# A change to a kernel

A Trainium2 kernel in Tile for eight cores. Each change is traced through the code before it is run; then its result is given, and at the end why.

## The inputs

From the reference program:

~~~python
kernel_name = 'mk_sandwich_d1_jaxref_r4_b2c2d7'
_drawn_inputs = setup_float32
def setup_float32(seed: int=0):
    np.random.seed(seed)
    _w = jnp.asarray
    def _L0_attn_setup():
        import jax, jax.numpy as jnp
        import numpy as np
        import math
        B, T, D = (4, 1024, 512)
        H = 16
        HD = D // H
        L = 64
        K_TOP = 4
        key = jax.random.key(0)
        ks = jax.random.split(key, 10)
        lim = 1.0 / math.sqrt(D)
        u = lambda k, shape: jax.random.uniform(k, shape, jnp.float32, -lim, lim)
        return {'hidden_states': jax.random.normal(ks[0], (B, T, D), jnp.float32), 'Wq': u(ks[1], (D, D)), 'bq': u(ks[2], (D,)), 'Wk': u(ks[3], (D, D)), 'bk': u(ks[4], (D,)), 'Wv': u(ks[5], (D, D)), 'bv': u(ks[6], (D,)), 'Wo': u(ks[7], (D, D)), 'bo': u(ks[8], (D,)), 'latent_keys': jax.random.normal(ks[9], (L, D), jnp.float32) * 0.1}
    _L0_attn_in = _L0_attn_setup()
    def _L0_ffn_setup():
        import jax, jax.numpy as jnp
        import numpy as np
        D_MODEL = 512
        D_EXPERT = 2048
        EPS = 1e-08
        def ternary_quant(w):
            scale = jnp.mean(jnp.abs(w)) + EPS
            q = jnp.clip(jnp.round(w / scale), -1.0, 1.0) * scale
            return w + jax.lax.stop_gradient(q - w)
        key = jax.random.key(0)
        k_x, k_up, k_gate, k_down = jax.random.split(key, 4)
        std_in = 1.0 / np.sqrt(D_MODEL)
        std_exp = 1.0 / np.sqrt(D_EXPERT)
        return {'x': jax.random.normal(k_x, (4, 512, D_MODEL), dtype=jnp.float32), 'W_up': jax.random.normal(k_up, (D_EXPERT, D_MODEL), dtype=jnp.float32) * std_in, 'W_gate': jax.random.normal(k_gate, (D_EXPERT, D_MODEL), dtype=jnp.float32) * std_in, 'W_down': jax.random.normal(k_down, (D_MODEL, D_EXPERT), dtype=jnp.float32) * std_exp}
    _L0_ffn_in = _L0_ffn_setup()
    _d = {'L0_attn_hidden_states': _L0_attn_in['hidden_states'], 'L0_attn_Wq': _L0_attn_in['Wq'], 'L0_attn_bq': _L0_attn_in['bq'], 'L0_attn_Wk': _L0_attn_in['Wk'], 'L0_attn_bk': _L0_attn_in['bk'], 'L0_attn_Wv': _L0_attn_in['Wv'], 'L0_attn_bv': _L0_attn_in['bv'], 'L0_attn_Wo': _L0_attn_in['Wo'], 'L0_attn_bo': _L0_attn_in['bo'], 'L0_attn_latent_keys': _L0_attn_in['latent_keys'], 'L0_ffn_W_up': _L0_ffn_in['W_up'], 'L0_ffn_W_gate': _L0_ffn_in['W_gate'], 'L0_ffn_W_down': _L0_ffn_in['W_down']}
    _x0 = _d['L0_attn_hidden_states']
    _d['L0_attn_hidden_states'] = jax.random.normal(jax.random.fold_in(jax.random.key(0), 1), (2, 2048, 512), dtype=_x0.dtype)
    del _x0
    return _d
def setup_float32(seed=0):
    import zlib
    import numpy as np
    out = dict(_drawn_inputs(seed))
    spreads = {}
    factors = {'L0_attn_bq': 3.303}
    for name, (base, spread) in spreads.items():
        noise = np.random.default_rng([zlib.crc32(name.encode()), seed]).standard_normal(out[name].shape)
        drawn = base * np.exp(spread * noise) if base else spread * noise
        out[name] = jnp.asarray(drawn.astype(out[name].dtype))
    for name, factor in factors.items():
        out[name] = (out[name] * factor).astype(out[name].dtype)
    return out
def setup_inputs():
    return {k: jnp.asarray(v).astype(jnp.bfloat16) for k, v in setup_float32(0).items()}
~~~

## The kernel

This version passes the check below.

~~~python
from concourse import mybir
from concourse.masks import make_identity
A = mybir.AluOpType
AF = mybir.ActivationFunctionType
ET = mybir.EngineType
BF = mybir.dt.bfloat16
F32 = mybir.dt.float32
X = mybir.AxisListType.X
SCALE = 32.0 ** -0.5
ALL = [list(range(8))]
NT = 4
PEC = 0.066
VERBOSE = True
FILL = False
WARM_TO = 12.0
def input_shard_spec():
    s = ("core_a", "core_b", "hbm")
    return {
        "L0_attn_hidden_states": (None, s, None),
        "L0_ffn_W_up": (s, None),
        "L0_ffn_W_gate": (s, None),
        "L0_ffn_W_down": (None, s),
    }
class Buf:
    def __init__(self, name, shape, dt, tag=None, bufs=1, space="sb"):
        self.name, self.shape, self.dt, self.tag, self.bufs, self.space = name, shape, dt, tag, bufs, space
        self.tile, self.users, self.left, self.free_at = None, 0, 0, 0.0
    def __getitem__(self, k):
        return self.tile[k]
class Node:
    __slots__ = ("engs", "fn", "reads", "writes", "prio", "deps", "succ", "nd", "ready", "idx", "eng", "start", "end",
                 "allocs", "bufs", "tail", "floor", "tab", "cols")
class Graph:
    LAT = 0.16
    def __init__(self):
        self.nodes, self.lastw, self.readers = [], {}, {}
    def add(self, engs, fn, reads=(), writes=(), prio=0, tail=None, floor=0.0, tab=None, cols=0):
        n = Node()
        n.engs, n.fn, n.prio, n.idx = engs, fn, prio, len(self.nodes)
        n.reads, n.writes, n.tail, n.floor, n.tab, n.cols = reads, writes, tail, floor, tab, cols
        deps = set()
        for k in reads:
            if k in self.lastw:
                deps.add(self.lastw[k])
        for k in writes:
            if k in self.lastw:
                deps.add(self.lastw[k])
            deps.update(self.readers.get(k, ()))
        deps.discard(n)
        for k in reads:
            self.readers.setdefault(k, []).append(n)
        for k in writes:
            self.lastw[k] = n
            self.readers[k] = []
        n.deps, n.succ, n.nd, n.ready = deps, [], len(deps), floor
        for d in deps:
            d.succ.append(n)
        n.bufs = {(k[0] if isinstance(k, tuple) else k) for k in (*reads, *writes)}
        n.bufs = [b for b in n.bufs if isinstance(b, Buf) and b.tag]
        n.allocs = []
        for b in n.bufs:
            b.users += 1
        self.nodes.append(n)
        return n
    TICK, WARM, FAST, COLD = 3.41, 3060, 0.066, 0.1067
    def pe_cost(self, s, cols, ticks):
        c = 0.0
        while cols > 0:
            k = int((s + c) // self.TICK)
            per = (self.FAST if ticks.get(k - 1, 0) >= self.WARM else self.COLD) / 128
            room = (k + 1) * self.TICK - (s + c) + 1e-6
            take = min(cols, room / per)
            cols -= take
            c += take * per
        return c
    def pe_book(self, s, cols, ticks):
        while cols > 0:
            k = int(s // self.TICK)
            per = (self.FAST if ticks.get(k - 1, 0) >= self.WARM else self.COLD) / 128
            room = (k + 1) * self.TICK - s + 1e-6
            take = min(cols, room / per)
            ticks[k] = ticks.get(k, 0) + take
            cols -= take
            s += take * per
    def schedule(self, filler=None, warm_from=0.0, warm_to=0.0):
        free, slots, held, ticks, tab = {}, {}, set(), {}, None
        for n in self.nodes:
            for b in n.bufs:
                b.left = b.users
                slots.setdefault(b.tag, [0.0] * b.bufs)
        pending = [n for n in self.nodes if n.nd == 0]
        order = []
        while pending:
            best = None
            for n in pending:
                need = {}
                r = n.ready
                ok = True
                for b in n.bufs:
                    if b not in held:
                        need[b.tag] = need.get(b.tag, 0) + 1
                for tag, c in need.items():
                    fs = sorted(slots[tag])
                    if len(fs) < c:
                        ok = False
                        break
                    r = max(r, fs[c - 1])
                if not ok:
                    continue
                mine = None
                for e, c in n.engs.items():
                    p = n.prio[0 if e == "PE" else 1] if isinstance(n.prio, tuple) else n.prio
                    s = max(r, free.get(e, 0.0))
                    if e == "ACT" and n.tab and n.tab != tab:
                        s = max(r, free.get(e, 0.0) + 1.3)
                    if e == "PE":
                        c = self.pe_cost(s, n.cols, ticks)
                    if mine is None or s + c < mine[0][2]:
                        mine = ((s, p, s + c, n.idx), n, e, s, c)
                if best is None or self.better(mine[0], best[0]):
                    best = mine
            assert best is not None, "schedule is stuck: " + str([n.idx for n in pending])
            _, n, e, s, c = best
            if e == "PE":
                f0 = max(free.get(e, 0.0), warm_from)
                gap = min(s, warm_to) - f0 - 0.1
                if filler is not None and gap > 0.1:
                    per = self.pe_cost(f0, 128, ticks)
                    k = int(gap / per)
                    if k:
                        f = Node()
                        f.idx, f.eng, f.start, f.end, f.bufs = n.idx, "PE", f0, f0 + k * per, []
                        f.fn = lambda e, k=k: filler(k)
                        self.pe_book(f0, 128 * k, ticks)
                        order.append(f)
                c = self.pe_cost(s, n.cols, ticks)
                self.pe_book(s, n.cols, ticks)
            if e == "ACT" and n.tab:
                tab = n.tab
            n.eng, n.start, n.end = e, s, s + c
            free[e] = n.end
            pending.remove(n)
            order.append(n)
            vis = n.end + (n.tail if n.tail is not None else self.LAT + (0.06 if e == "PE" else 0.0))
            for b in n.bufs:
                if b not in held:
                    held.add(b)
                    slots[b.tag].remove(min(slots[b.tag]))
                b.free_at = max(b.free_at, vis)
                b.left -= 1
                if b.left == 0:
                    slots[b.tag].append(b.free_at)
            for m in n.succ:
                lat = 0.0 if (m.engs.keys() == {"PE"} and e == "PE") else vis - n.end
                m.ready = max(m.ready, n.end + lat)
                m.nd -= 1
                if m.nd == 0:
                    pending.append(m)
        return sorted(order, key=lambda n: (n.start, n.idx))
    @staticmethod
    def better(a, b):
        if a[0] < b[0] - 0.02:
            return True
        if a[0] > b[0] + 0.02:
            return False
        return a[1:] < b[1:]
def kernel(tc, ins, outs):
    nc = tc.nc
    out = outs[0] if isinstance(outs, (list, tuple)) else outs
    x_in = ins["L0_attn_hidden_states"]
    mm = nc.tensor.matmul
    ENG = {"DVE": nc.vector, "ACT": nc.scalar, "POOL": nc.gpsimd}
    g = Graph()
    consts = []
    def const(name, shape, dt):
        b = Buf(name, shape, dt)
        consts.append(b)
        return b
    def work(name, shape, dt, bufs=2, tag=None):
        return Buf(name, shape, dt, tag=tag or name, bufs=bufs)
    def bank(name, tag, bufs, dt=F32):
        return Buf(name, [128, 512] if dt == F32 else [128, 1024], dt, tag=tag, bufs=bufs, space="ps")
    xt = const("xt", [128, NT, 512], BF)
    wraw = const("wraw", [128, 3, 1024], BF)
    awt = const("awt", [128, 3, 4, 512], BF)
    aw = [const(f"aw{i}", [128, 4, 512], BF) for i in range(3)]
    lat = const("lat", [128, 512], BF)
    bqp = const("bqp", [128, 512], BF)
    bop = const("bop", [128, 512], BF)
    bo1 = const("bo1", [1, 512], BF)
    bvc = const("bvc", [128, 4], BF)
    small = const("small", [128, 3], F32)
    smallall = const("smallall", [128, 8, 3], F32)
    qs = [const(f"qs{i}", [128, 1024], BF) for i in range(3)]
    wT = const("wT", [128, 3, 1024], BF)
    wall = [const(f"wall{i}", [128, 8, 1024], BF) for i in range(3)]
    gath = [const(f"gath{i}", [128, 8, 512], BF) for i in range(NT)]
    y_out = [const(f"yo{i}", [128, 512], BF) for i in range(NT)]
    x1s = [const(f"x1_{i}", [128, 512], BF) for i in range(NT)]
    x2T = [const(f"x2T{i}", [128, 4, 128], BF) for i in range(NT)]
    ident = const("ident", [128, 128], BF)
    onesf = const("onesf", [128, 128], F32)
    onesb = const("onesb", [128, 128], BF)
    mhalf = const("mhalf", [128, 1], F32)
    lbd = const("lbd", [128, 4, 4, 64], BF)
    lv = const("lv", [128, 8, 128], BF)
    sc = const("sc", [128, 3], F32)
    c192 = const("c192", [128, 1], F32)
    inv = const("inv", [128, 3], F32)
    epsc = const("epsc", [128, 1], F32)
    def evac(dst, src, reads, writes, prio, cols, bf):
        def fn(e):
            d, s = dst(), src()
            if e == "ACT":
                nc.scalar.copy(d, s)
            else:
                nc.vector.tensor_copy(d, s)
        per = cols / 0.96e3 * (0.5 if bf else 1.0)
        g.add({"ACT": 0.05 + cols / 1.2e3, "DVE": 0.065 + per}, fn, reads, writes, prio)
    def dve(cost, fn, reads, writes, prio):
        g.add({"DVE": cost}, lambda e: fn(), reads, writes, prio)
    def act(cost, fn, reads, writes, prio, tab=None):
        g.add({"ACT": cost}, lambda e: fn(), reads, writes, prio, tab=tab)
    def pool(cost, fn, reads, writes, prio):
        g.add({"POOL": cost}, lambda e: fn(), reads, writes, prio)
    def pe(cols, fn, reads, writes, prio):
        g.add({"PE": cols / 128 * PEC}, lambda e: fn(), reads, writes, prio, cols=cols)
    nload = [0]
    def load(nbytes, fn, writes):
        nload[0] += 1
        g.add({"DMA": max(0.38, nbytes / 330e3)}, lambda e: fn(), (), writes, -100 + nload[0], tail=1.0, floor=1.2)
    def load_x(t):
        b, h = divmod(t, 2)
        load(131072, lambda: nc.sync.dma_start(out=xt[:, t, :], in_=x_in[b, h * 128:(h + 1) * 128, :]), [(xt, t)])
    def load_aw(i, lo, hi):
        nm = ("L0_attn_Wq", "L0_attn_Wv", "L0_attn_Wo")[i]
        load(131072 * (hi - lo), lambda: nc.sync.dma_start(
            out=aw[i][:, lo:hi, :], in_=ins[nm].rearrange("(t p) d -> p t d", p=128)[:, lo:hi, :]),
            [(aw[i], o) for o in range(lo, hi)])
    def load_w(i):
        nm = ("L0_ffn_W_up", "L0_ffn_W_gate", "L0_ffn_W_down")[i]
        t = 4 if i == 2 else 2
        load(262144, lambda: nc.sync.dma_start(out=wraw[:, i, :].rearrange("p (t d) -> p t d", t=t),
                                               in_=ins[nm].rearrange("(t p) d -> p t d", p=128)), [(wraw, i)])
    def load_lat(hf):
        load(65536, lambda: nc.sync.dma_start(out=lat[hf * 64:(hf + 1) * 64, :], in_=ins["L0_attn_latent_keys"][:, :]),
             [(lat, hf)])
    load_x(0)
    load_w(0)
    load_w(1)
    load_w(2)
    load_aw(0, 0, 2)
    load_aw(0, 2, 4)
    load_lat(0)
    load_x(1)
    load(1024, lambda: nc.sync.dma_start(out=bqp[0:1, :], in_=ins["L0_attn_bq"].rearrange("(o d) -> o d", o=1)), [(bqp, "r")])
    load_aw(1, 0, 4)
    load_lat(1)
    load_aw(2, 0, 4)
    load(1024, lambda: nc.sync.dma_start(out=bo1[:], in_=ins["L0_attn_bo"].rearrange("(o d) -> o d", o=1)), [bo1])
    load(1024, lambda: nc.sync.dma_start(out=bvc[:], in_=ins["L0_attn_bv"].rearrange("(t p) -> p t", p=128)), [bvc])
    load_x(2)
    load_x(3)
    def aw_transposes(i, prio):
        for oo in range(2):
            ps = bank(f"psw{i}{oo}", "ug", 3, BF)
            def fn(o2, oo=oo, ps=ps):
                o = oo * 2 + o2
                for k in range(4):
                    nc.tensor.transpose(ps[:, k * 256 + o2 * 128:k * 256 + o2 * 128 + 128],
                                        aw[i][:, o, k * 128:(k + 1) * 128], ident[:])
            for o2 in range(2):
                pe(512, lambda o2=o2, fn=fn: fn(o2), [(aw[i], oo * 2 + o2), ident], [(ps, o2)], prio)
            evac(lambda oo=oo: awt[:, i, :, oo * 256:oo * 256 + 256],
                 lambda ps=ps: ps[:].rearrange("p (k d) -> p k d", k=4),
                 [(ps, 0), (ps, 1)], [(awt, i, oo)], prio, 1024, True)
    AWT = lambda i: [(awt, i, 0), (awt, i, 1)]
    def latents(prio):
        ps = bank("pslat", "ug", 3, BF)
        def fn():
            for k in range(4):
                nc.tensor.transpose(ps[:, k * 64:(k + 1) * 64], lat[0:64, k * 128:(k + 1) * 128], ident[0:64, 0:64])
        pe(512, fn, [(lat, 0), ident], [ps], prio)
        for j in range(4):
            dve(0.2, lambda j=j: nc.vector.tensor_copy(
                lbd[32 * j:32 * j + 32, :, j, :], ps[32 * j:32 * j + 32, 0:256].rearrange("p (g l) -> p g l", g=4)),
                [ps, (lbd, "z")], [(lbd, j)], prio)
        for p in range(2):
            for q in range(2):
                pool(0.23, lambda p=p, q=q: nc.gpsimd.tensor_copy(
                    lv[64 * p:64 * p + 64, q::2, (2 * q + p) * 32:(2 * q + p + 1) * 32],
                    lat[64 * p:64 * p + 64, :].rearrange("l (m j d) -> l m j d", m=4, j=4)[:, :, 2 * q + p, :]),
                    [(lat, p), (lv, "z")], [(lv, p, q)], prio + 1)
    LBD = [(lbd, j) for j in range(4)]
    LV = [(lv, p, q) for p in range(2) for q in range(2)]
    def bias_row(prio):
        ps = bank("psbias", "ug", 3)
        def fn():
            for k in range(4):
                mm(ps[0:1, :], bvc[:, k:k + 1], awt[:, 2, k, :], start=(k == 0), stop=(k == 3))
        pe(2600, fn, AWT(2) + [bvc], [ps], prio)
        dve(0.6, lambda: nc.vector.tensor_tensor(bop[0:1, :], ps[0:1, :], bo1[:], A.add), [ps, bo1, (bop, "z")], [(bop, "r")], prio)
    def ffn_weights(cc, prio):
        def bcast(i):
            cc.remote_dma_broadcast_einops(wall[i][:], qs[i][:], remote_sem=cc.sems[1 + i], repeat="R p f -> S p R f")
            cc.wait_inc(cc.sems[1 + i], 16, acquire=[wall[i][:]])
        def bsmall():
            cc.remote_dma_broadcast_einops(smallall[:], small[:], remote_sem=cc.sems[0], repeat="R p f -> S p R f")
            cc.wait_inc(cc.sems[0], 16, acquire=[smallall[:]])
        for i in range(3):
            def fn(e, i=i):
                if e == "ACT":
                    nc.scalar.activation(qs[i][:], wraw[:, i, :], AF.Abs, accum_out=small[:, i:i + 1])
                else:
                    nc.vector.tensor_reduce(small[:, i:i + 1], wraw[:, i, :], X, A.add, apply_absolute_value=True)
            g.add({"ACT": 1.04} if i != 1 else {"DVE": 1.135}, fn, [(wraw, i)], [(small, i), qs[i]], -2)
        g.add({"POOL": 0.06}, lambda e: bsmall(), [(small, 0), (small, 1), (small, 2)], [smallall], -2, tail=4.3)
        for i in range(3):
            ps = bank(f"pswf{i}", "ug", 3, BF)
            def tr(h, i=i, ps=ps):
                for j in range(4 * h, 4 * h + 4):
                    if i < 2:
                        m, k = divmod(j, 4)
                        src = wraw[:, m, i * 512 + k * 128:i * 512 + (k + 1) * 128]
                    else:
                        et, dt_ = divmod(j, 4)
                        src = wraw[:, 2, dt_ * 256 + et * 128:dt_ * 256 + (et + 1) * 128]
                    nc.tensor.transpose(ps[:, j * 128:(j + 1) * 128], src, ident[:])
            for h in range(2):
                pe(512, lambda h=h, tr=tr: tr(h), [(wraw, h if i < 2 else 2), ident], [(ps, h)], prio)
            evac(lambda i=i: wT[:, i, :], lambda ps=ps: ps[:], [(ps, 0), (ps, 1)], [(wT, i, 0), (wT, i, 1)], prio, 1024, True)
        pss = bank("pss", "mm", 2)
        pe(400, lambda: mm(pss[:, 0:24], onesf[:], smallall[:].rearrange("p r f -> p (r f)"), start=True, stop=True),
           [smallall, onesf], [pss], -2)
        def fsc():
            nc.vector.tensor_reduce(sc[:], pss[:, 0:24].rearrange("p (r f) -> p f r", r=8), X, A.add)
        dve(0.1, fsc, [pss], [sc], -2)
        dve(0.07, lambda: nc.vector.tensor_scalar(sc[:], sc[:], 2.0 ** -20, 1e-8, A.mult, A.add), [sc], [sc], -2)
        dve(0.09, lambda: nc.vector.reciprocal(inv[:], sc[:]), [sc], [inv], -2)
        for i in range(3):
            for h in range(2):
                m = h if i < 2 else 2
                lo, hi = h * 512, (h + 1) * 512
                c1 = lambda i=i, lo=lo, hi=hi: wT[:, i, lo:hi]
                def fq1(e, c1=c1, m=m):
                    if e == "ACT":
                        nc.scalar.activation(c1(), c1(), AF.Identity, scale=inv[:, m:m + 1], bias=c192[:])
                    else:
                        nc.vector.tensor_scalar(c1(), c1(), inv[:, m:m + 1], 192.0, A.mult, A.add)
                g.add({"ACT": 0.66, "DVE": 0.26}, fq1, [(wT, i, h), inv, c192], [(wT, i, h)], -2)
                dve(0.2, lambda c1=c1: nc.vector.tensor_scalar(c1(), c1(), 191.0, 193.0, A.max, A.min),
                    [(wT, i, h)], [(wT, i, h)], -2)
                def fq3(e, c1=c1, i=i, lo=lo, hi=hi):
                    ENG[e].tensor_scalar(qs[i][:, lo:hi], c1(), 192.0, None, A.subtract)
                g.add({"DVE": 0.2, "POOL": 0.58}, fq3, [(wT, i, h)], [(qs[i], h), qs[i]], -2)
            g.add({"POOL": 0.06}, lambda e, i=i: bcast(i), [(qs[i], 0), (qs[i], 1)], [(qs[i], "sent")], -2, tail=0.5)
            g.add({"DMA": 5.83}, lambda e: None, [(qs[i], "sent")], [wall[i]], -2, tail=1.5)
        dve(0.07, lambda: nc.vector.tensor_tensor(epsc[:], inv[:, 1:2], inv[:, 2:3], A.mult), [inv], [epsc], 50)
        dve(0.07, lambda: nc.vector.tensor_tensor(epsc[:], epsc[:], epsc[:], A.mult), [epsc], [epsc], 50)
        dve(0.07, lambda: nc.vector.tensor_scalar(epsc[:], epsc[:], 1e-5, None, A.mult), [epsc], [epsc], 50)
    def stats(src, reads, tag, t, prio):
        st = work(f"{tag}st{t}", [128, 6], F32, tag=tag + "st")
        mv = work(f"{tag}mv{t}", [128, 2], F32, tag=tag + "mv")
        dve(0.6, lambda: nc.vector.bn_stats(st[:], src()), reads, [st], prio)
        dve(0.075, lambda: nc.vector.bn_aggr(mv[:], st[:]), [st], [mv], prio)
        return mv
    def rstd(mv, eps, er, tag, t, prio):
        ve = work(f"{tag}ve{t}", [128, 1], F32, tag=tag + "ve")
        r = work(f"{tag}r{t}", [128, 1], F32, tag=tag + "r")
        dve(0.07, lambda: nc.vector.tensor_scalar(ve[:], mv[:, 1:2], eps(), None, A.add), [mv] + er, [ve], prio)
        pool(0.505, lambda: nc.gpsimd.tensor_tensor(r[:], ve[:], mhalf[:], A.pow), [ve, mhalf], [r], prio)
        return r
    def norm(src, reads, tag, t, prio):
        mv = stats(src, reads, tag, t, prio)
        r = rstd(mv, lambda: 1e-5, [], tag, t, prio)
        xn = work(f"{tag}xn{t}", [128, 512], BF, tag=tag + "xn")
        dve(0.32, lambda: nc.vector.tensor_scalar(xn[:], src(), mv[:, 0:1], r[:], A.subtract, A.mult), reads + [mv, r], [xn], prio)
        return xn
    def transpose_in(xn, xT, tag, t, prio):
        ps = bank(f"pst{tag}{t}", "tr", 1, BF)
        def fn():
            for k in range(4):
                nc.tensor.transpose(ps[:, k * 128:(k + 1) * 128], xn[:, k * 128:(k + 1) * 128], ident[:])
        pe(512, fn, [xn, ident], [ps], prio)
        evac(lambda: xT[:].rearrange("p k t -> p (k t)"), lambda: ps[:, 0:512], [ps], [xT], prio, 512, True)
    def affine(ps, mv, r, add, add_key, dst, tag, t, prio):
        nmr = work(f"{tag}nmr{t}", [128, 1], F32, tag=tag + "nmr")
        dve(0.13, lambda: nc.vector.tensor_scalar(nmr[:], mv[:, 0:1], r[:], -1.0, A.mult, A.mult), [mv, r], [nmr], prio)
        yn = work(f"{tag}yn{t}", [128, 512], BF, tag=tag + "yn")
        act(0.66, lambda: nc.scalar.activation(yn[:], ps[:], AF.Identity, scale=r[:], bias=nmr[:]), [ps, r, nmr], [yn], prio)
        dve(0.335, lambda: nc.vector.tensor_tensor(dst[:], yn[:], add(), A.add), [yn, add_key], [dst], prio)
    def attn(t):
        P = (t, t + 10)
        xn = norm(lambda: xt[:, t, :], [(xt, t)], "a", t, P)
        xnT = work(f"xnT{t}", [128, 4, 128], BF, tag="xnT", bufs=3)
        transpose_in(xn, xnT, "a", t, P)
        psq = bank(f"psq{t}", "mm", 2)
        def fq(m):
            o = psq[:, m * 128:(m + 1) * 128]
            for k in range(4):
                mm(o, awt[:, 0, k, m * 128:(m + 1) * 128], xnT[:, k, :], start=(k == 0), stop=False)
            mm(o, bqp[:, m * 128:(m + 1) * 128], onesb[:], start=False, stop=True)
        for m in range(4):
            pe(640, lambda m=m: fq(m), [xnT, (awt, 0, m // 2), (bqp, "r"), (bqp, "z"), onesb], [(psq, m)], P)
        qT = work(f"qT{t}", [128, 4, 128], BF, tag="qT")
        evac(lambda: qT[:].rearrange("p m t -> p (m t)"), lambda: psq[:], [(psq, m) for m in range(4)], [qT], P, 512, False)
        lg = work(f"lg{t}", [128, 16, 64], F32, tag="lgs")
        m8 = work(f"m8{t}", [128, 16, 8], F32, tag="m8")
        d = work(f"d{t}", [128, 16, 64], F32, tag="d", bufs=1)
        e = work(f"e{t}", [128, 16, 64], BF, tag="e")
        for hf in range(2):
            hs = slice(8 * hf, 8 * hf + 8)
            pl = bank(f"pl{t}{hf}", "lg", 2)
            def fl(hf=hf, pl=pl):
                for j in range(2):
                    k = 2 * hf + j
                    mm(pl[:, j * 256:(j + 1) * 256], qT[:, k, :], lbd[:, k, :, :].rearrange("p j l -> p (j l)"), start=True, stop=True)
            pe(512, fl, [qT] + LBD, [pl], P)
            evac(lambda hs=hs: lg[:, hs, :].rearrange("p h l -> p (h l)"), lambda pl=pl: pl[:], [pl], [(lg, hf)], P, 512, False)
        for hf in range(2):
            hs = slice(8 * hf, 8 * hf + 8)
            def fmax(hf=hf, q=0):
                for h in range(8 * hf + 4 * q, 8 * hf + 4 * q + 4):
                    nc.vector.max(m8[:, h, :], lg[:, h, :])
            for q in range(2):
                dve(0.54, lambda fmax=fmax, q=q: fmax(q=q), [(lg, hf)], [(m8, hf, q)], P)
            MX = [(m8, hf, 0), (m8, hf, 1)]
            def fsub(en, hs=hs):
                ENG[en].tensor_tensor(d[:, hs, :], lg[:, hs, :], m8[:, hs, 0:1].broadcast_to([128, 8, 64]), A.subtract)
            g.add({"POOL": 0.99, "DVE": 0.6}, fsub, [(lg, hf)] + MX, [(d, hf)], P)
            act(0.52, lambda hs=hs: nc.scalar.activation(e[:, hs, :], d[:, hs, :], AF.Exp, scale=SCALE), [(d, hf)], [(e, hf)], P, "exp")
        M8 = [(m8, a, b) for a in range(2) for b in range(2)]
        d4 = work(f"d4{t}", [128, 16, 4], F32, tag="d4")
        e4 = work(f"e4{t}", [128, 16, 4], F32, tag="e4")
        s4 = work(f"s4{t}", [128, 16], F32, tag="s4")
        dve(0.135, lambda: nc.vector.tensor_tensor(d4[:], m8[:, :, 0:4], m8[:, :, 0:1].broadcast_to([128, 16, 4]), A.subtract), M8, [d4], P)
        act(0.15, lambda: nc.scalar.activation(e4[:], d4[:], AF.Exp, scale=SCALE), [d4], [e4], P, "exp")
        dve(0.135, lambda: nc.vector.tensor_reduce(s4[:], e4[:], X, A.add), [e4], [s4], P)
        dve(0.17, lambda: nc.vector.reciprocal(s4[:], s4[:]), [s4], [s4], P)
        mask = work(f"mask{t}", [128, 16, 64], BF, tag="mask")
        er = work(f"er{t}", [128, 16, 64], BF, tag="er")
        w = work(f"w{t}", [128, 16, 64], BF, tag="w")
        for hf in range(2):
            hs = slice(8 * hf, 8 * hf + 8)
            dve(0.6, lambda hs=hs: nc.vector.tensor_tensor(
                mask[:, hs, :], lg[:, hs, :], m8[:, hs, 3:4].broadcast_to([128, 8, 64]), A.is_ge),
                [(lg, hf), (m8, hf, 0), (m8, hf, 1)], [(mask, hf)], P)
            def fer(en, hs=hs):
                ENG[en].tensor_tensor(er[:, hs, :], e[:, hs, :], s4[:, hs].unsqueeze(2).broadcast_to([128, 8, 64]), A.mult)
            g.add({"POOL": 0.99, "DVE": 0.6}, fer, [(e, hf), s4], [(er, hf)], P)
            dve(0.335, lambda hs=hs: nc.vector.tensor_tensor(w[:, hs, :], er[:, hs, :], mask[:, hs, :], A.mult),
                [(er, hf), (mask, hf)], [(w, hf)], P)
        pst = bank(f"pswt{t}", "tr", 1, BF)
        wTt = work(f"wTt{t}", [128, 8, 128], BF, tag="wTt")
        wf = lambda: w[:].rearrange("p h l -> p (h l)")
        for hf in range(2):
            def ftr(hf=hf):
                for b in range(4 * hf, 4 * hf + 4):
                    nc.tensor.transpose(pst[:, b * 128:(b + 1) * 128], wf()[:, b * 128:(b + 1) * 128], ident[:])
            pe(512, ftr, [(w, hf), ident], [(pst, hf)], P)
        evac(lambda: wTt[:].rearrange("p b t -> p (b t)"), lambda: pst[:], [(pst, 0), (pst, 1)], [wTt], P, 1024, True)
        psa = bank(f"psa{t}", "mm", 2)
        def fv():
            for m in range(4):
                for k in range(4):
                    mm(psa[:, m * 128:(m + 1) * 128], awt[:, 1, k, m * 128:(m + 1) * 128], xnT[:, k, :],
                       start=(m == 0 and k == 0), stop=False, skip_group_check=True)
        pe(2048, fv, [xnT, (w, 1)] + AWT(1), [psa], P)
        def fw():
            for b in range(8):
                m = b // 2
                mm(psa[:, m * 128:(m + 1) * 128], lv[:, b, :], wTt[:, b, :], start=False, stop=(b == 7), skip_group_check=True)
        pe(1024, fw, [wTt, psa] + LV, [psa], P)
        aT = work(f"aT{t}", [128, 4, 128], BF, tag="aT")
        evac(lambda: aT[:].rearrange("p m t -> p (m t)"), lambda: psa[:], [psa], [aT], P, 512, False)
        pso = bank(f"pso{t}", "mm", 2)
        def fo():
            for k in range(4):
                mm(pso[:], aT[:, k, :], awt[:, 2, k, :], start=(k == 0), stop=False)
            mm(pso[:], onesb[:], bop[:], start=False, stop=True)
        pe(2560, fo, [aT, (bop, "r"), (bop, "z"), onesb] + AWT(2), [pso], P)
        mv = stats(lambda: pso[:], [pso], "o", t, P)
        r = rstd(mv, lambda: 1e-5, [], "o", t, P)
        affine(pso, mv, r, lambda: xt[:, t, :], (xt, t), x1s[t], "o", t, P)
        x2n = norm(lambda: x1s[t][:], [x1s[t]], "f", t, P)
        transpose_in(x2n, x2T[t], "f", t, P)
    def ffn(t, cc):
        P = (20 + t, t)
        hid = work(f"hid{t}", [128, 16, 128], BF, tag="hid")
        for gi in range(4):
            et, r0 = divmod(gi, 2)
            pu = bank(f"pu{t}{gi}", "ug", 3)
            pg = bank(f"pg{t}{gi}", "ug", 3)
            for m, ps in ((0, pu), (1, pg)):
                for j in range(4):
                    def f(m=m, ps=ps, j=j, et=et, r0=r0):
                        r = r0 * 4 + j
                        for k in range(4):
                            c = m * 512 + k * 128
                            mm(ps[:, j * 128:(j + 1) * 128], wall[et][:, r, c:c + 128], x2T[t][:, k, :],
                               start=(k == 0), stop=(k == 3))
                    pe(512, f, [x2T[t], wall[et]], [(ps, j)], P)
            sl = work(f"sl{t}{gi}", [128, 512], BF, tag="sl")
            act(0.57, lambda pu=pu, sl=sl: nc.scalar.activation(sl[:], pu[:], AF.Silu, scale=sc[:, 0:1]),
                [(pu, j) for j in range(4)] + [sc], [sl], P, "silu")
            dve(0.6, lambda pg=pg, sl=sl, gi=gi: nc.vector.tensor_tensor(
                hid[:, gi * 4:(gi + 1) * 4, :].rearrange("p j t -> p (j t)"), sl[:], pg[:], A.mult),
                [sl] + [(pg, j) for j in range(4)], [(hid, gi)], P)
        py = bank(f"py{t}", "mm", 2)
        for gi in range(4):
            def f(gi=gi):
                for i in range(gi * 4, gi * 4 + 4):
                    et, r = divmod(i, 8)
                    mm(py[:], hid[:, i, :], wall[2][:, r, et * 512:(et + 1) * 512], start=(i == 0), stop=(i == 15))
            pe(2048, f, [(hid, gi), wall[2]], [py], P)
        mv = stats(lambda: py[:], [py], "y", t, P)
        r = rstd(mv, lambda: epsc[:], [epsc], "y", t, P)
        affine(py, mv, r, lambda: x1s[t][:], x1s[t], y_out[t], "y", t, P)
        def send(e):
            cc.remote_dma_broadcast_einops(gath[t][:], y_out[t][:], remote_sem=cc.sems[4 + t], repeat="R p f -> S p R f")
            cc.wait_inc(cc.sems[4 + t], 16, acquire=[gath[t][:]])
        g.add({"POOL": 0.06}, send, [y_out[t]], [gath[t]], P, tail=6.0)
        def store(e):
            b, h = divmod(t, 2)
            dst = out[b, :, :].rearrange("(r i) d -> i r d", r=8)[h * 128:(h + 1) * 128, :, :]
            nc.sync.dma_start(out=dst, in_=gath[t][:])
        g.add({"SP": 0.1}, store, [gath[t]], [], P)
    pool(0.9, lambda: make_identity(nc, ident[:]), [], [ident], -5)
    pool(0.46, lambda: nc.gpsimd.memset(bqp[:], 0.0), [], [(bqp, "z")], -4)
    pool(0.88, lambda: nc.gpsimd.memset(lv[:], 0.0), [], [(lv, "z")], 5)
    pool(0.46, lambda: nc.gpsimd.memset(bop[:], 0.0), [], [(bop, "z")], 6)
    dve(0.14, lambda: nc.vector.memset(onesb[:], 1.0), [], [onesb], -4)
    dve(0.01, lambda: nc.vector.memset(mhalf[:], -0.5), [], [mhalf], -5)
    dve(0.54, lambda: nc.vector.memset(lbd[:], 0.0), [], [(lbd, "z")], -4)
    dve(0.01, lambda: nc.vector.memset(c192[:], 192.0), [], [c192], -5)
    dve(0.14, lambda: nc.vector.memset(onesf[:], 1.0), [], [onesf], -3)
    class Late:
        cc = None
        def __getattr__(self, k):
            return getattr(Late.cc, k)
    cc = Late()
    aw_transposes(0, -1)
    latents(-1)
    ffn_weights(cc, 0)
    aw_transposes(1, 0)
    aw_transposes(2, 1)
    bias_row(1)
    for t in range(NT):
        attn(t)
    for t in range(NT):
        ffn(t, cc)
    wb = {}
    def filler(k):
        if "t" not in wb:
            wb["t"] = wb["pool"].tile([128, 512], F32, name="warm", tag="tr", bufs=1)
        for _ in range(k):
            mm(wb["t"][:, 0:128], ident[:], ident[:], start=True, stop=True)
    order = g.schedule(filler if FILL else None, 2.0, WARM_TO)
    if VERBOSE:
        busy = {}
        for n in order:
            busy.setdefault(n.eng, []).append(n.end - n.start)
        print("model end", max(n.end for n in order), {k: round(sum(v), 1) for k, v in busy.items()})
    with (
        tc.sbuf_pool(name="const", bufs=1) as cp,
        tc.sbuf_pool(name="work", bufs=2) as wp,
        tc.psum_pool(name="ps", bufs=1) as pp,
    ):
        for b in consts:
            b.tile = cp.tile(b.shape, b.dt, name=b.name)
        with tc.collective(
            replica_groups=ALL,
            shared_outs=[smallall[:]] + [w[:] for w in wall] + [q[:] for q in gath],
            sems=4 + NT,
        ) as real, tc.manual_schedule(engines={ET.PE, ET.DVE, ET.Activation, ET.Pool, ET.SP}):
            Late.cc = real
            wb["pool"] = pp
            for n in order:
                for b in n.bufs:
                    if b.tile is None:
                        b.tile = (pp if b.space == "ps" else wp).tile(b.shape, b.dt, name=b.name, tag=b.tag, bufs=b.bufs)
                n.fn(n.eng)
~~~

## The check

Each version is built for the chip and then run in the instruction-level simulator with its race detector on. The run must end, and the outputs must be finite and agree with the reference within bounds. A version can fail by a data race, a semaphore race, a deadlock, NaN or inf, wrong values, a read of memory that it has not written, or a refusal by the build. The simulator fills memory that was never written with NaN and refuses most reads of bytes that still belong to an earlier tile. Tile gives a tile its slot at its first write; tiles of one tag take their slots in the order in which the code first writes them, while other ready work may be reordered; a deadlock over slots is found when the kernel is built. The race detector takes semaphore waits and drains, with what follows from them, as order. Queue order serves between TensorE's matmuls and transposes, except in the row-tile case below; on another engine it does not order a compute instruction's write after an earlier compute instruction's read, whatever the distance. It also counts as data races, when nothing orders them, two engines on one PSUM bank and 32-partition quadrant, reads included; two matmuls from different row tiles of one tiling mode into one bank and quadrant; and two Pool instructions in which different Q7 cores both read or both write the same 16 partitions, the cores being counted from each operand's start partition. A wait on an engine's compute instruction covers its earlier compute instructions. Most reads of SBUF or PSUM bytes last written under another tensor's name are refused, padding included.

## Change 1, to the kernel above

~~~diff
--- before.py
+++ after.py
@@ -189,8 +189,8 @@
     bop = const("bop", [128, 512], BF)
     bo1 = const("bo1", [1, 512], BF)
     bvc = const("bvc", [128, 4], BF)
-    small = const("small", [128, 3], F32)
-    smallall = const("smallall", [128, 8, 3], F32)
+    small = const("small", [128, 6], F32)
+    smallall = const("smallall", [128, 8, 6], F32)
     qs = [const(f"qs{i}", [128, 1024], BF) for i in range(3)]
     wT = const("wT", [128, 3, 1024], BF)
     wall = [const(f"wall{i}", [128, 8, 1024], BF) for i in range(3)]
@@ -206,6 +206,7 @@
     lv = const("lv", [128, 8, 128], BF)
     sc = const("sc", [128, 3], F32)
     c192 = const("c192", [128, 1], F32)
+    m192 = const("m192", [128, 1], F32)
     inv = const("inv", [128, 3], F32)
     epsc = const("epsc", [128, 1], F32)
     def evac(dst, src, reads, writes, prio, cols, bf):
@@ -226,25 +227,25 @@
     def pe(cols, fn, reads, writes, prio):
         g.add({"PE": cols / 128 * PEC}, lambda e: fn(), reads, writes, prio, cols=cols)
     nload = [0]
-    def load(nbytes, fn, writes):
+    def load(nbytes, fn, writes, after=()):
         nload[0] += 1
-        g.add({"DMA": max(0.38, nbytes / 330e3)}, lambda e: fn(), (), writes, -100 + nload[0], tail=1.0, floor=1.2)
-    def load_x(t):
+        g.add({"DMA": max(0.38, nbytes / 330e3)}, lambda e: fn(), after, writes, -100 + nload[0], tail=1.0, floor=1.2)
+    def load_x(t, after=()):
         b, h = divmod(t, 2)
-        load(131072, lambda: nc.sync.dma_start(out=xt[:, t, :], in_=x_in[b, h * 128:(h + 1) * 128, :]), [(xt, t)])
-    def load_aw(i, lo, hi):
+        load(131072, lambda: nc.sync.dma_start(out=xt[:, t, :], in_=x_in[b, h * 128:(h + 1) * 128, :]), [(xt, t)], after)
+    def load_aw(i, lo, hi, after=()):
         nm = ("L0_attn_Wq", "L0_attn_Wv", "L0_attn_Wo")[i]
         load(131072 * (hi - lo), lambda: nc.sync.dma_start(
             out=aw[i][:, lo:hi, :], in_=ins[nm].rearrange("(t p) d -> p t d", p=128)[:, lo:hi, :]),
-            [(aw[i], o) for o in range(lo, hi)])
+            [(aw[i], o) for o in range(lo, hi)], after)
     def load_w(i):
         nm = ("L0_ffn_W_up", "L0_ffn_W_gate", "L0_ffn_W_down")[i]
         t = 4 if i == 2 else 2
         load(262144, lambda: nc.sync.dma_start(out=wraw[:, i, :].rearrange("p (t d) -> p t d", t=t),
                                                in_=ins[nm].rearrange("(t p) d -> p t d", p=128)), [(wraw, i)])
-    def load_lat(hf):
+    def load_lat(hf, after=()):
         load(65536, lambda: nc.sync.dma_start(out=lat[hf * 64:(hf + 1) * 64, :], in_=ins["L0_attn_latent_keys"][:, :]),
-             [(lat, hf)])
+             [(lat, hf)], after)
     load_x(0)
     load_w(0)
     load_w(1)
@@ -254,13 +255,14 @@
     load_lat(0)
     load_x(1)
     load(1024, lambda: nc.sync.dma_start(out=bqp[0:1, :], in_=ins["L0_attn_bq"].rearrange("(o d) -> o d", o=1)), [(bqp, "r")])
-    load_aw(1, 0, 4)
-    load_lat(1)
-    load_aw(2, 0, 4)
-    load(1024, lambda: nc.sync.dma_start(out=bo1[:], in_=ins["L0_attn_bo"].rearrange("(o d) -> o d", o=1)), [bo1])
-    load(1024, lambda: nc.sync.dma_start(out=bvc[:], in_=ins["L0_attn_bv"].rearrange("(t p) -> p t", p=128)), [bvc])
-    load_x(2)
-    load_x(3)
+    def late_loads():
+        load_aw(1, 0, 4, SMALL)
+        load_lat(1, SMALL)
+        load_aw(2, 0, 4, SMALL)
+        load(1024, lambda: nc.sync.dma_start(out=bo1[:], in_=ins["L0_attn_bo"].rearrange("(o d) -> o d", o=1)), [bo1], SMALL)
+        load(1024, lambda: nc.sync.dma_start(out=bvc[:], in_=ins["L0_attn_bv"].rearrange("(t p) -> p t", p=128)), [bvc], SMALL)
+        load_x(2, SMALL)
+        load_x(3, SMALL)
     def aw_transposes(i, prio):
         for oo in range(2):
             ps = bank(f"psw{i}{oo}", "ug", 3, BF)
@@ -274,6 +276,7 @@
             evac(lambda oo=oo: awt[:, i, :, oo * 256:oo * 256 + 256],
                  lambda ps=ps: ps[:].rearrange("p (k d) -> p k d", k=4),
                  [(ps, 0), (ps, 1)], [(awt, i, oo)], prio, 1024, True)
+    SMALL = [(small, i, h) for i in range(3) for h in range(2)]
     AWT = lambda i: [(awt, i, 0), (awt, i, 1)]
     def latents(prio):
         ps = bank("pslat", "ug", 3, BF)
@@ -308,13 +311,15 @@
             cc.remote_dma_broadcast_einops(smallall[:], small[:], remote_sem=cc.sems[0], repeat="R p f -> S p R f")
             cc.wait_inc(cc.sems[0], 16, acquire=[smallall[:]])
         for i in range(3):
-            def fn(e, i=i):
-                if e == "ACT":
-                    nc.scalar.activation(qs[i][:], wraw[:, i, :], AF.Abs, accum_out=small[:, i:i + 1])
-                else:
-                    nc.vector.tensor_reduce(small[:, i:i + 1], wraw[:, i, :], X, A.add, apply_absolute_value=True)
-            g.add({"ACT": 1.04} if i != 1 else {"DVE": 1.135}, fn, [(wraw, i)], [(small, i), qs[i]], -2)
-        g.add({"POOL": 0.06}, lambda e: bsmall(), [(small, 0), (small, 1), (small, 2)], [smallall], -2, tail=4.3)
+            for h in range(2):
+                def fn(e, i=i, h=h):
+                    col, src = small[:, h * 3 + i:h * 3 + i + 1], wraw[:, i, h * 512:(h + 1) * 512]
+                    if e == "ACT":
+                        nc.scalar.activation(y_out[3][:], src, AF.Abs, accum_out=col)
+                    else:
+                        nc.vector.tensor_reduce(col, src, X, A.add, apply_absolute_value=True)
+                g.add({"ACT": 0.62, "DVE": 0.6}, fn, [(wraw, i)], [(small, i, h)], -2)
+        g.add({"POOL": 0.06}, lambda e: bsmall(), SMALL, [smallall], -2, tail=3.0)
         for i in range(3):
             ps = bank(f"pswf{i}", "ug", 3, BF)
             def tr(h, i=i, ps=ps):
@@ -330,12 +335,11 @@
                 pe(512, lambda h=h, tr=tr: tr(h), [(wraw, h if i < 2 else 2), ident], [(ps, h)], prio)
             evac(lambda i=i: wT[:, i, :], lambda ps=ps: ps[:], [(ps, 0), (ps, 1)], [(wT, i, 0), (wT, i, 1)], prio, 1024, True)
         pss = bank("pss", "mm", 2)
-        pe(400, lambda: mm(pss[:, 0:24], onesf[:], smallall[:].rearrange("p r f -> p (r f)"), start=True, stop=True),
-           [smallall, onesf], [pss], -2)
-        def fsc():
-            nc.vector.tensor_reduce(sc[:], pss[:, 0:24].rearrange("p (r f) -> p f r", r=8), X, A.add)
-        dve(0.1, fsc, [pss], [sc], -2)
-        dve(0.07, lambda: nc.vector.tensor_scalar(sc[:], sc[:], 2.0 ** -20, 1e-8, A.mult, A.add), [sc], [sc], -2)
+        def fsum():
+            for r in range(16):
+                mm(pss[:, 0:3], onesf[:], smallall[:].rearrange("p r (h f) -> p (r h) f", h=2)[:, r, :], start=(r == 0), stop=(r == 15))
+        pe(400, fsum, [smallall, onesf], [pss], -2)
+        dve(0.09, lambda: nc.vector.tensor_scalar(sc[:], pss[:, 0:3], 1e-8, None, A.add), [pss], [sc], -2)
         dve(0.09, lambda: nc.vector.reciprocal(inv[:], sc[:]), [sc], [inv], -2)
         for i in range(3):
             for h in range(2):
@@ -351,8 +355,11 @@
                 dve(0.2, lambda c1=c1: nc.vector.tensor_scalar(c1(), c1(), 191.0, 193.0, A.max, A.min),
                     [(wT, i, h)], [(wT, i, h)], -2)
                 def fq3(e, c1=c1, i=i, lo=lo, hi=hi):
-                    ENG[e].tensor_scalar(qs[i][:, lo:hi], c1(), 192.0, None, A.subtract)
-                g.add({"DVE": 0.2, "POOL": 0.58}, fq3, [(wT, i, h)], [(qs[i], h), qs[i]], -2)
+                    if e == "ACT":
+                        nc.scalar.activation(qs[i][:, lo:hi], c1(), AF.Identity, bias=m192[:])
+                    else:
+                        nc.vector.tensor_scalar(qs[i][:, lo:hi], c1(), 192.0, None, A.subtract)
+                g.add({"DVE": 0.2, "ACT": 0.57}, fq3, [(wT, i, h), m192], [(qs[i], h), qs[i]], -2)
             g.add({"POOL": 0.06}, lambda e, i=i: bcast(i), [(qs[i], 0), (qs[i], 1)], [(qs[i], "sent")], -2, tail=0.5)
             g.add({"DMA": 5.83}, lambda e: None, [(qs[i], "sent")], [wall[i]], -2, tail=1.5)
         dve(0.07, lambda: nc.vector.tensor_tensor(epsc[:], inv[:, 1:2], inv[:, 2:3], A.mult), [inv], [epsc], 50)
@@ -427,7 +434,7 @@
             MX = [(m8, hf, 0), (m8, hf, 1)]
             def fsub(en, hs=hs):
                 ENG[en].tensor_tensor(d[:, hs, :], lg[:, hs, :], m8[:, hs, 0:1].broadcast_to([128, 8, 64]), A.subtract)
-            g.add({"POOL": 0.99, "DVE": 0.6}, fsub, [(lg, hf)] + MX, [(d, hf)], P)
+            g.add({"POOL": 0.99}, fsub, [(lg, hf)] + MX, [(d, hf)], P)
             act(0.52, lambda hs=hs: nc.scalar.activation(e[:, hs, :], d[:, hs, :], AF.Exp, scale=SCALE), [(d, hf)], [(e, hf)], P, "exp")
         M8 = [(m8, a, b) for a in range(2) for b in range(2)]
         d4 = work(f"d4{t}", [128, 16, 4], F32, tag="d4")
@@ -533,7 +540,8 @@
     dve(0.01, lambda: nc.vector.memset(mhalf[:], -0.5), [], [mhalf], -5)
     dve(0.54, lambda: nc.vector.memset(lbd[:], 0.0), [], [(lbd, "z")], -4)
     dve(0.01, lambda: nc.vector.memset(c192[:], 192.0), [], [c192], -5)
-    dve(0.14, lambda: nc.vector.memset(onesf[:], 1.0), [], [onesf], -3)
+    dve(0.01, lambda: nc.vector.memset(m192[:], -192.0), [], [m192], -5)
+    dve(0.14, lambda: nc.vector.memset(onesf[:], 2.0 ** -20), [], [onesf], -3)
     class Late:
         cc = None
         def __getattr__(self, k):
@@ -542,6 +550,7 @@
     aw_transposes(0, -1)
     latents(-1)
     ffn_weights(cc, 0)
+    late_loads()
     aw_transposes(1, 0)
     aw_transposes(2, 1)
     bias_row(1)
~~~

### Trace

1. The diff, hunk by hunk.
 - `small` grows to [128, 6] and `smallall` to [128, 8, 6], F32.
 - New const `m192` [128, 1] F32.
 - `load`, `load_x`, `load_aw` and `load_lat` take `after`, passed as the node's reads.
 - Seven loads (Wv, `load_lat(1)`, Wo, bo, bv, x2, x3) move into `late_loads()`, gated on `SMALL`.
 - `SMALL` is a list of six keys `(small, i, h)`.
 - The abs sums become six half sums on ACT or DVE; ACT writes its full result into `y_out[3]`.
 - The totals become 16 accumulating matmuls into `pss[:, 0:3]`; the 2^-20 factor moves into `onesf`.
 - `fq3` may run on DVE or ACT instead of DVE or POOL.
 - `fsub` runs on POOL only.
 - Memset of `m192`; `onesf` holds 2^-20.
 - `late_loads()` is called after `ffn_weights(cc, 0)`.

2. Sizes. `small` adds 12 bytes a partition, `smallall` 96, `m192` 4 before padding. Growth is small, so no sum is needed. The broadcast `"R p f -> S p R f"` with f = 6 matches [128, 8, 6] on the receiving side, and `cc.sems[0]` still waits for 16.

3. Half sums. For i=0, h=0 the column is 0 and the source `wraw[:, 0, 0:512]`; for i=1, h=1 the column is 3+1=4; for i=2, h=1 it is 5. All six columns 0..5 are written once, so every byte of `small` is defined before `bsmall` sends it. ACT's full output goes to `y_out[3]`, [128, 512] BF, the shape of the source slice. Could that junk meet the real `y_out[3]`? The graph does not list it, but Tile tracks the tile accesses themselves; the real write is `affine(py, ..., y_out[t], ...)` for t=3, whose scale chain runs through `wall` and therefore through these sums. The later DVE write replaces all 512 columns before `send` reads them, and Tile orders the two writers. Closed.

4. Removing `qs[i]` from the sum nodes. `fq3` is now the first writer of `qs[i]`: halves 0:512 and 512:1024 both come before `bcast(i)`, which reads keys `(qs[i], 0)` and `(qs[i], 1)`. All 1024 columns are defined.

5. The matmul total. `smallall` viewed as `p (r h) f` gives 16 rows of 3: row 0 is core 0, h=0; row 7 is core 3, h=1; row 15 is core 7, h=1. Start is set at r=0 and stop at r=15, one open group in its bank, which is how the Trainium skill's PSUM page begins a matmul accumulation chain. Each weight has 2048·512 = 2^20 elements, so 2^-20 gives the mean. `onesf` has no other reader. The following DVE op reads `pss[:, 0:3]`, written on all 128 partitions, adds 1e-8 and fills `sc`. Values stand.

6. `fq3` on ACT: `AF.Identity` with `bias=m192[:]`, so c1 - 192, with c1 in {191, 192, 193} exact in BF. `m192` is written by a DVE memset, and the node lists it as a read. The result is -1, 0 or 1 on either engine. Legal operands, SBUF to SBUF.

7. `fsub` on POOL only: inputs `lg` and `m8` in SBUF, output `d` in SBUF. GpSimd touches no PSUM here, and the engine was already one of its choices. Closed.

8. `late_loads` closures. `SMALL` is assigned in `kernel` before either `ffn_weights` or `late_loads` is called, so the name resolves. Do the moved loads still precede their readers in the graph? `Graph.add` gives a read a dependency only by `if k in self.lastw: deps.add(self.lastw[k])`, so a writer added after its reader is not seen. The call order is now `aw_transposes(0, -1)`, `latents(-1)`, `ffn_weights(cc, 0)`, `late_loads()`, `aw_transposes(1, 0)`, `aw_transposes(2, 1)`, `bias_row(1)`, attn, ffn.

9. Key by key. `(aw[1], o)` is read by `aw_transposes(1, 0)`, after the load. `(aw[2], o)` likewise by `aw_transposes(2, 1)`. `bo1` and `bvc` are read in `bias_row(1)`, after. `(xt, 2)` and `(xt, 3)` are read in `attn`, after. `aw[0]`, `bqp`, `(lat, 0)`, `xt` 0 and 1 and `wraw` are still loaded at the top. `(lat, 1)` remains.

10. `(lat, 1)`. `latents` adds four POOL nodes with `[(lat, p), (lv, "z")]` as reads; for p=1 the body is `lv[64:128, q::2, ...]` from `lat[64:128, :]`. When these are added, `lastw` has no `(lat, 1)`: its only writer is `load_lat(1, SMALL)`, inside `late_loads`, called two lines later. So the p=1 copies depend only on the `lv` memset.

11. The load then comes with `writes` = `[(lat, 1)]`, and `deps.update(self.readers.get(k, ()))` makes it depend on those two copies. The order is thus inverted on every schedule: both copies first, the load after them.

12. Does the emitted code really put the copies first? `schedule` returns nodes sorted by start, and the final loop calls `n.fn(n.eng)` in that order. The pool queue by the model: identity 0 to 0.9, `bqp` memset to 1.36, `lv` memset to 2.24, `bop` memset to 2.70, then the p=1 copies from about 2.70. `load_lat(1)` also waits for the six sums of `wraw`, whose loads start at the 1.2 floor after x0 and take about 0.8 each, so it starts well after 4. Even `load_lat(0)` follows five or more loads, near 5.6. The copies are therefore issued before any write of `lat` at all.

13. Could Tile restore the intended order? It takes dependencies from the traced order: a read followed by a write of the same bytes becomes a write that waits for the read, not the reverse. No other line writes `lat[64:128, :]`. The copies read bytes no one has written, and `lv` on partitions 64..127 would carry them into `fw`'s matmuls, hence `psa`.

14. Weighing. The sums, the mean, the `y_out[3]` scratch and the ACT form of `fq3` all close. The inverted `(lat, 1)` pair is certain on every schedule and is met early, on the Pool queue. If the read itself were let through, NaN in `lv` would follow, but the cause met first is the read of `lat` before its load. The forecast is a failure by a read of never-written memory.

Verdict before the run: it reads memory that it has not written, or goes out of bounds (chance of passing: 3 in 100).

### Result

The version read memory that it had not written, or went out of bounds.

~~~text
concourse.bass_interp.WorkerFailure: Worker process crashed during simulation: 1 (exit code 1), 2 (exit code 1), 3 (exit code 1), 4 (exit code 1), 5 (exit code 1), 6 (exit code 1), 7 (exit code 1)
Worker 1 raised RuntimeError: Attempt to read data for sbuf tensor lat_109 (id: 12) accessed memory that's uninitialized
(The other workers' errors are in this exception's `raised`, and on stderr.)
~~~

## Trying a fix

Step 10 found it: `lat_109` in worker 1's message is `lat`, read by the two p=1 copies before `load_lat(1, SMALL)`. `latents` must be added after `late_loads()`, which must itself follow the sums; moving that call keeps the load gated. The other workers' texts are not printed.

~~~diff
--- before.py
+++ after.py
@@ -549,7 +549,7 @@
     cc = Late()
     aw_transposes(0, -1)
-    latents(-1)
     ffn_weights(cc, 0)
     late_loads()
+    latents(-1)
     aw_transposes(1, 0)
     aw_transposes(2, 1)
~~~

With `(lat, 1)` in `lastw`, both p=1 copies start after their load in the sorted order. `(lat, 0)` is loaded at the top, and the readers of `lbd` and `lv` are added later, in `attn`. No space changes. The new order may shift the `ug` banks and Pool work, and a fault in the half sums or the shared `y_out[3]` scratch could have been hidden. The sums, counts and queue orders recounted show none, so a pass is likely. Chance of passing: 88 in 100.

The patched version passed the check.

The run confirms that with `latents(-1)` added after `late_loads()` the build passes the check; the patched version was not run on a chip. The patch cures the fault: both p=1 copies now wait for their load, and no hunk of the change is taken back. All of `latents` moves, though only those copies needed it; they could instead be split off and added after `late_loads()`. No hunk was tested alone.

## Why change 1 failed

The rule that decides the case comes from the kernel's own code: `Graph.add` links a read only to a writer added before it, and a writer added later is made to follow the earlier readers. Tile then takes its order from the emitted code. Before the change `load_lat(1)` stood among the loads at the top, ahead of `latents(-1)`, and that placement protected the copies.

A chip would be harmed (not run): the copies would take whatever bytes SBUF held into `lv`, and through `fw` into `psa`.

The trace in hindsight. The forecast was right. Steps 10 and 11 decided it, and step 8 set out the rule that carries this. The load times in step 12, "near 5.6", are those of the kernel's own cost model, and nothing hangs on them, because the dependency alone fixes the order. Step 14's choice of the uninitialized read over a later NaN is borne out by the message. The patched version keeps the half sums, the `y_out[3]` scratch, the 16 matmuls and the choice of ACT for `fq3`, so nothing that steps 3 to 7 close failed the check there; which engine that run used for the optional ACT forms is not printed.

To carry over. When a load is moved later in a kernel whose own graph builder links reads only to writers already added, check for each moved key that every reader is added after the new call site.
